# A change to a kernel

A Trainium2 kernel in raw Bass. Each change is traced through the code before it is run; then its result is given, and at the end why.

## The inputs

The reference program's inputs, by name, type and shape:

~~~text
L0_attn_x: float32 [2, 1024, 512]
L0_attn_Wu: float32 [512, 512]
L0_attn_bu: float32 [512]
L0_attn_Wv: float32 [512, 512]
L0_attn_bv: float32 [512]
L0_attn_Wg1: float32 [128, 512]
L0_attn_bg1: float32 [128]
L0_attn_Wg2: float32 [512, 128]
L0_attn_bg2: float32 [512]
L0_attn_conv_w: float32 [512, 1, 3]
L0_attn_conv_b: float32 [512]
L0_ffn_gate_weight: float32 [8, 512]
L0_ffn_wi: float32 [8, 512, 2048]
L0_ffn_wo: float32 [8, 2048, 512]
~~~

## The kernel

This version passes the check below. Parts that the changes do not touch are left out, as marked.

~~~python
from contextlib import ExitStack
import concourse.bass as bass
from concourse import mybir
ALU = mybir.AluOpType
ACT = mybir.ActivationFunctionType
F32 = mybir.dt.float32
F32R = mybir.dt.float32r
BF16 = mybir.dt.bfloat16
I32 = mybir.dt.int32
AX_X = mybir.AxisListType.X
P = 128
BATCH, SEQ, D = 2, 1024, 512
T = BATCH * SEQ
TILES = T // P
DC = D // P
E, INTER = 8, 2048
CAP = 320
SLOTS = E * CAP
CHUNKS = 3
ROWS = [128, 128, 64]
Q = E * CHUNKS
WIDTHS = (192, 240, 272, 288, 304, 320)
NARROW = 2
JOINT = WIDTHS[NARROW - 1]
PLACED = (240, 192, 272, 288, 304, 320)
SECOND = 256
assert JOINT <= SECOND and sorted(PLACED) == list(WIDTHS)
GROUP = 4
GROUPS = TILES // GROUP
GT = GROUP * P
BATCHES = 2
SPLIT = (8, 12)
HALF_B = (12, 14)
VISITED = (2, 6)
MOST = 12
PAIR = 2
PAIRED = TILES // PAIR
RING_T = 8
RING_P = RING_T // PAIR
LT = 4
NW = len(WIDTHS)
CODE = 3
PT = PAIR * P
STRIP = 32
UNIT = 512
UNITS = INTER // UNIT
PAIRS = INTER // 512
HALF = 256
STEPS = INTER // HALF
BLOCK = 256
WARM = 8
WARM_X1 = 14
WARM_RANKS = 7
WARM_LANES = 3
ICS = HALF // P
DH = D // 4
ROW1, WEIGHT, RSTD, SHIFT = range(4)
FACTS = 4
EPS = 1e-5
KB = 1024
def tiles_of(n, b):
    return slice(0, SPLIT[n]) if b == 0 else slice(SPLIT[n], TILES)
GATE0, BU0, BV0, BG20, CB0, BG10, CW0, SMALL = 0, 32, 36, 40, 44, 48, 49, 64
def build_kernel(nc, x, wuT, wvT, wg1T, wg2T, small_in, wi, wo, out):
# ... lines 65 to 67 left out
    x1 = nc.dram_tensor("x1", [T + SLOTS, D], F32, kind="Internal").ap()
    with ExitStack() as ctx:
        base = (nc.sbuf_base + 31) // 32 * 32
        top = [base]
        def at(name, shape, dt, offset):
            return nc.alloc_sbuf_tensor_at(name, shape, dt, offset=offset)
        def size(shape, dt):
            n = 2 if dt is BF16 else 4
            for s in shape[1:]:
                n *= s
            return (n + 31) // 32 * 32
        def put(name, shape, dt):
            t = at(name, shape, dt, top[0])
            top[0] += size(shape, dt)
            return t
        a_xt = top[0]
        xt = put("xt", [P, TILES, D], F32)
        a_xn = top[0]
        xn = put("xn", [P, TILES, D], F32)
        wu = [put(f"wu{k}", [P, DC, D], F32R) for k in "hl"]
        wv = [put(f"wv{k}", [P, DC, D], F32R) for k in "hl"]
# ... lines 89 to 126 left out
        one_col = put("one_col", [P, 1], F32)
        shared = top[0]
        raw_wi = [put(f"raw_wi{k}", [P, DC, UNIT], F32) for k in range(2)]
        raw_wo = [put(f"raw_wo{k}", [P, DC, UNIT], F32) for k in range(2)]
        wih = put("wih", [P, 2, DC, HALF], F32R)
        wil = put("wil", [P, 2, DC, HALF], F32R)
        woh = put("woh", [P, 2, ICS, D], F32R)
        wol = put("wol", [P, 2, ICS, D], F32R)
        a_gel = top[0]
        gel = put("gel", [P, 2, ICS, CAP], F32)
        ht = put("ht", [P, 2, ICS, 2, CAP], F32R)
        hth, htl = ht[:, :, :, 0, :], ht[:, :, :, 1, :]
        dth = put("dth", [P, DC, CAP], F32R)
        dtl = put("dtl", [P, DC, CAP], F32R)
        eoT = put("eoT", [P, DC, CAP], F32)
        ffn_top = top[0]
        rows = [at(f"rows{k}", [P, CHUNKS, D], F32, a_xt + 20 * KB + k * size([P, CHUNKS, D], F32)) for k in range(2)]
        dn = at("dn", [P, CHUNKS, D], F32, a_xn)
        raw_u = [at(f"raw_u{k}", [P, DC, D], F32, a_xt + 8 * KB * k) for k in range(2)]
        raw_g1 = at("raw_g1", [P, DC, DH], F32, a_xt + 16 * KB)
        raw_g2 = at("raw_g2", [P, D], F32, a_xt + 18 * KB)
        top[0] = shared
        xT = put("xT", [P, DC, SEQ + 2], F32)
        glh = put("glh", [P, 2, DC, GT], F32R)
        a_xTt = top[0]
        assert a_xTt >= shared + 32 * KB
        xTh = [put("xTh0", [P, DC, GT], F32R)]
        xTl = [put("xTl0", [P, DC, GT], F32R)]
        xTh += [put("xTh1", [P, DC, GT], F32R)]
        xTl += [put("xTl1", [P, DC, GT], F32R)]
        gll = put("gll", [P, 2, DC, GT], F32R)
        hid = put("hid", [P, GT], F32)
        hh = put("hh", [P, GT], F32R)
        hl = put("hl", [P, GT], F32R)
        gate = put("gate", [P, GT], F32)
        ug = put("ug", [P, GT], F32)
        vg = [put(f"vg{k}", [P, GT], F32) for k in range(2)]
        xTt = at("xTt", [P, RING_T, D], F32, a_xTt)
        lgT = put("lgT", [P, 2, PT], F32)
        sel = put("sel", [P, TILES, E], F32)
        ohb = put("ohb", [P, TILES, E], BF16)
        r8 = put("r8", [P, TILES, E], F32)
        t8 = put("t8", [P, 9, TILES], F32)
        a_batch = a_xTt + 4 * size([P, DC, GT // 2], F32)
        at_lane = at("at_lane", [P, TILES, P], F32, a_batch)
        at_place = at("at_place", [P, TILES, Q], F32, a_batch + size([P, TILES, P], F32))
        at_facts = at("at_facts", [P, TILES, FACTS, Q], F32, a_batch + size([P, TILES, P + Q], F32))
        assert max(top[0], ffn_top) <= nc.sbuf_usable_end, (top[0], ffn_top, nc.sbuf_usable_end)
        acc = [ctx.enter_context(nc.psum_tensor(f"acc{k}", [P, 512], F32)) for k in range(4)]
        psH = [ctx.enter_context(nc.psum_tensor(f"psH{k}", [P, 512], F32)) for k in range(2)]
        psT = [ctx.enter_context(nc.psum_tensor(f"psT{k}", [P, 512], F32)) for k in range(2)]
        ps_logitT = [acc[k][:, 0:PT] for k in (0, 1)]
        ps_logit = [acc[k][:, 0:MOST * E].rearrange("p (t e) -> p t e", e=E) for k in (2, 3)]
        ps_taken = acc[0][:, 0:E]
        ps_rank = [k[:, P:P + MOST * E].rearrange("p (t e) -> p t e", e=E) for k in (acc[2], psH[1])]
        ps_mean = acc[0][:, 0:E]
        ps_table = psH[0][:, 0:Q * FACTS].rearrange("p (f q) -> p q f", q=Q)
        def sem(name):
            return ctx.enter_context(nc.semaphore(name))
        class Layer:
            def __init__(self, n):
                self.var_done = sem(f"var_done{n}")
                self.rstd_done = sem(f"rstd_done{n}")
                self.xT_done = sem(f"xT_done{n}")
                self.xT_copied = sem(f"xT_copied{n}")
                self.logits_done = sem(f"logits_done{n}")
                self.lgT_copied = sem(f"lgT_copied{n}")
                self.folded = sem(f"folded{n}")
                self.diff_done = sem(f"diff_done{n}")
                self.exp_done = sem(f"exp_done{n}")
                self.oh_done = sem(f"oh_done{n}")
                self.rank_done = sem(f"rank_done{n}")
                self.rank_used = sem(f"rank_used{n}")
                self.taken_done = sem(f"taken_done{n}")
                self.place_done = sem(f"place_done{n}")
                self.lanes_done = sem(f"lanes_done{n}")
                self.facts_pool = sem(f"facts_pool{n}")
                self.facts_dve = sem(f"facts_dve{n}")
                self.tabled = sem(f"tabled{n}")
                self.src_set = sem(f"src_set{n}")
                self.now_set = sem(f"now_set{n}")
                self.dn_done = sem(f"dn_done{n}")
                self.wi_in = [sem(f"wi_in{n}_{k}") for k in range(2)]
                self.wo_in = [sem(f"wo_in{n}_{k}") for k in range(2)]
                self.wi_hi = sem(f"wi_hi{n}")
                self.wi_lo = sem(f"wi_lo{n}")
                self.wo_hi = sem(f"wo_hi{n}")
                self.wo_lo = sem(f"wo_lo{n}")
                self.h_ready = sem(f"h_ready{n}")
                self.gelu_done = sem(f"gelu_done{n}")
                self.ht_hi = sem(f"ht_hi{n}")
                self.ht_lo = sem(f"ht_lo{n}")
                self.mm2a_done = sem(f"mm2a_done{n}")
                self.acc_done = sem(f"acc_done{n}")
                self.eoT_sum = sem(f"eoT_sum{n}")
                self.eoT_copied = sem(f"eoT_copied{n}")
                self.tokT_done = sem(f"tokT_done{n}")
                self.dt_hi = sem(f"dt_hi{n}")
                self.dt_lo = sem(f"dt_lo{n}")
                self.outT_done = sem(f"outT_done{n}")
                self.out_dve = sem(f"out_dve{n}")
                self.kept = sem(f"kept{n}")
                self.res_out = sem(f"res_out{n}")
                self.last_T = sem(f"last_T{n}")
        layers = [Layer(0), Layer(1)]
        x_tile = [sem(f"x_tile{j}") for j in range(GROUP)]
        x_in = [sem(f"x_in{p}") for p in range(GROUP // PAIR, PAIRED)]
        small_loaded = sem("small_loaded")
        w_raw_in = sem("w_raw_in")
        uv_hi = sem("uv_hi")
        uv_lo = sem("uv_lo")
        g_hi = sem("g_hi")
        g_lo = sem("g_lo")
        pool_const = sem("pool_const")
        banks_set = sem("banks_set")
        fold_set = sem("fold_set")
        gates_set = sem("gates_set")
        gates_summed = sem("gates_summed")
        may_send = sem("may_send")
        gathered = [[sem(f"gathered{a}_{k}") for k in range(CHUNKS)] for a in range(2)]
        dve_seq = sem("dve_seq")
        x1_tile = [sem(f"x1_tile{j}") for j in range(GROUP)]
        x1_in = [sem(f"x1_in{g}") for g in range(1, GROUPS)]
        n_xn0 = sem("n_xn0")
        n_var = sem("n_var")
        n_rstd = sem("n_rstd")
        n_xn = sem("n_xn")
        n_T = sem("n_T")
        n_xT = sem("n_xT")
        n_pad = sem("n_pad")
        n_xTh = sem("n_xTh")
        n_xTd = sem("n_xTd")
        n_xTl = sem("n_xTl")
        p_ring = sem("p_ring")
        a_h = sem("a_h")
        d_hh = sem("d_hh")
        d_hl = sem("d_hl")
        a_gate = sem("a_gate")
        d_ug = sem("d_ug")
        d_vg = sem("d_vg")
        d_glob = sem("d_glob")
        a_glh = sem("a_glh")
        d_gll = sem("d_gll")
        a_conv = sem("a_conv")
        d_tap = sem("d_tap")
        d_conv = sem("d_conv")
        p_conv = sem("p_conv")
        d_addc = sem("d_addc")
        p_uv = sem("p_uv")
        d_addu = sem("d_addu")
        block = ctx.enter_context(nc.Block())
        TURNED = (acc[0], acc[1], psH[1], psH[0])
        HELD = [(2, psH[1]), (0, psT[0]), (1, psT[1])]
        RING = 1 + 3 * DC
        def i_first(g, c):
            return 1 + RING * g + 3 * c
        def i_gate(g, c):
            return i_first(g, c) + (g == 0 and c == 0)
        def i_u(g, c):
            return i_first(g, c) + (g > 0 or c > 0)
        def i_v(g, c):
            return i_first(g, c) + (3 if c == DC - 1 and g < GROUPS - 1 else 2)
        def i_h(g):
            return i_u(g - 1, DC - 1) + 1 if g else 0
        def convT(g, c):
            return xn[:, GROUP * g + c, :]
        @block.sync
        def _(sp):
            sp.dma_start(small[:, :], small_in).then_inc(small_loaded, 16)
            for j in (0, 2):
                sp.dma_start(xt[:, j, :], x_tiles[:, j, :]).then_inc(x_tile[j], 16)
            for p in range(GROUP // PAIR, PAIRED):
                q = slice(p * PAIR, (p + 1) * PAIR)
                sp.dma_start(xt[:, q, :], x_tiles[:, q, :]).then_inc(x_in[p - GROUP // PAIR], 16)
            def load_wi(s, e, u, k):
                sp.dma_start(raw_wi[k][:, :, :],
                             wi[bass.ds(e, 1), :, u * UNIT:(u + 1) * UNIT]
                             .rearrange("a (c p) i -> p (a c) i", p=P)).then_inc(s.wi_in[k], 16)
            def load_wo(s, e, u, k):
                sp.dma_start(raw_wo[k][:, :, :],
                             wo[bass.ds(e, 1), u * UNIT:(u + 1) * UNIT, :]
                             .rearrange("a (c p) d -> p (a c) d", p=P)).then_inc(s.wo_in[k], 16)
            for n, s in enumerate(layers):
                if n == 1:
                    def keep(g, s=s):
                        sp.wait_ge(d_addu, GROUP * (g + 1))
                        q = slice(g * GROUP, (g + 1) * GROUP)
                        sp.dma_start(out_tiles[:, q, :], xt[:, q, :]).then_inc(s.kept, 16)
                    keep(0)
                    keep(1)
                    sp.wait_ge(d_conv, DC * GROUPS)
                for k in range(2):
                    load_wi(s, 0, k, k)
                for k in range(2):
                    if n == 1:
                        sp.wait_ge(p_uv, GROUP * (GROUPS - 1 + k))
                    load_wo(s, 0, k, k)
                    if n == 1:
                        keep(2 + k)
                def ahead(e, k, s=s):
                    done = e * STEPS + 2 * (k + 1)
                    sp.wait_ge(s.wi_lo, done)
                    load_wi(s, e + (k + 2) // UNITS, (k + 2) % UNITS, k % 2)
                    sp.wait_ge(s.wo_lo, done)
                    load_wo(s, e + (k + 2) // UNITS, (k + 2) % UNITS, k % 2)
                for k in range(CHUNKS):
                    sp.wait_ge(gathered[0][k], 16 * (E // 2) * n + 16)
                for k in range(UNITS):
                    ahead(0, k)
                    if n == 0:
                        q = slice(k * T // UNITS, (k + 1) * T // UNITS)
                        sp.dma_start(x1[q, :], x_rows[q, :]).then_inc(s.kept, 16)
                if n == 0:
                    sp.wait_ge(s.xT_done, TILES)
                    sp.wait_ge(s.var_done, BATCHES)
                    sp.dma_start(raw_u[0][:, :, :], wuT.rearrange("(c p) r -> p c r", p=P)).then_inc(w_raw_in, 16)
                    sp.dma_start(raw_u[1][:, :, :], wvT.rearrange("(c p) r -> p c r", p=P)).then_inc(w_raw_in, 16)
                    sp.dma_start(raw_g1[:, :, :], wg1T.rearrange("(c p) r -> p c r", p=P)).then_inc(w_raw_in, 16)
                    sp.dma_start(raw_g2[:, :], wg2T).then_inc(w_raw_in, 16)
                with sp.Fori(1, E - 1) as e:
                    for k in range(UNITS):
                        ahead(e, k)
                for k in range(UNITS - 2):
                    ahead(E - 1, k)
                if n == 0:
                    sp.wait_ge(uv_lo, 2 * DC)
                    sp.wait_ge(g_lo, 2)
                    sp.wait_ge(s.res_out, 48 * E)
                    x1_tiles = x1[0:T, :].rearrange("(n p) d -> p n d", p=P)
                    for j in (0, 2):
                        sp.dma_start(xt[:, j, :], x1_tiles[:, j, :]).then_inc(x1_tile[j], 16)
                    for g in range(1, GROUPS):
                        q = slice(g * GROUP, (g + 1) * GROUP)
                        sp.dma_start(xt[:, q, :], x1_tiles[:, q, :]).then_inc(x1_in[g - 1], 16)
            sp.wait_ge(layers[1].res_out, 48 * E)
        @block.gpsimd
        def _(pool):
            pool.memset(ones[:, :], 1.0).then_inc(pool_const, 1)
            pool.memset(ident[:, :], 0.0).then_inc(pool_const, 1)
            pool.memset(tri[:, :], 1.0).then_inc(pool_const, 1)
            pool.memset(mean_w[:, :], 1.0 / D).then_inc(pool_const, 1)
            pool.memset(expo[:, :], -0.5).then_inc(pool_const, 1)
            pool.wait_ge(pool_const, 5)
            pool.affine_select(out=ident[:, :], in_=ident[:, :], compare_op=ALU.not_equal, fill=1.0,
                               base=0, pattern=[[-1, P]], channel_multiplier=1).then_inc(pool_const, 1)
            pool.affine_select(out=tri[:, :], in_=tri[:, :], compare_op=ALU.is_ge, fill=0.0,
                               base=0, pattern=[[1, P]], channel_multiplier=-1).then_inc(pool_const, 1)
            pool.iota(desc[:, :, :], [[0, MOST], [-1, E]], base=E, channel_multiplier=0,
                      allow_small_or_imprecise_dtypes=True).then_inc(pool_const, 1)
            pool.iota(facts[:, :, ROW1], [[P, TILES]], base=1, channel_multiplier=1,
                      allow_small_or_imprecise_dtypes=True).then_inc(pool_const, 1)
            pool.iota(lanes[:, :], [[1, P]], base=1, channel_multiplier=0,
                      allow_small_or_imprecise_dtypes=True).then_inc(pool_const, 1)
            pool.iota(places[:, :], [[1, Q]], base=-Q, channel_multiplier=0,
                      allow_small_or_imprecise_dtypes=True).then_inc(pool_const, 1)
            pool.iota(trash[:, :].rearrange("p (e k) -> p e k", e=E), [[CAP, E], [P, CHUNKS]], base=T,
                      channel_multiplier=1, allow_small_or_imprecise_dtypes=True).then_inc(pool_const, 1)
            for k, w in enumerate(WIDTHS[:-1]):
                ins = pool.memset(least[:, :, k:k + 1], float(w))
            ins.then_inc(pool_const, 1)
            def power(g, q, var_sem, rstd_sem):
                pool.wait_ge(var_sem, g + 1)
                pool.tensor_tensor(rstd[:, q], var[:, q], expo[:, q], ALU.pow).then_inc(rstd_sem, 1)
                pool.wait_ge(rstd_sem, 2 * g + 1)
                pool.tensor_tensor(shift[:, q], neg_mean[:, q], rstd[:, q], ALU.mult).then_inc(rstd_sem, 1)
            def spread_facts(b, s):
                pool.wait_ge(s.place_done, b + 1)
                q = tiles_of(layers.index(s), b)
                end = HALF_B[layers.index(s)] if b else q.stop
                for t in range(q.start, end, LT):
                    r = slice(t, min(t + LT, end))
                    each = [P, r.stop - r.start, FACTS, Q]
                    pool.tensor_tensor(at_facts[:, r], at_place[:, r, :].unsqueeze(2).to_broadcast(each),
                                       facts[:, r, :].unsqueeze(3).to_broadcast(each),
                                       ALU.mult).then_inc(s.facts_pool, 1)
            def gather(e, a, source, s):
                pool.wait_ge(s.src_set, e + 1)
                if not isinstance(e, int):
                    pool.sem_inc(may_send, 1)
                for k in range(CHUNKS):
                    pool.indirect_dma_start(rows[a][:, k, :], None, source,
                                            bass.IndirectOffsetOnAxis(ap=src_now[:, a, k:k + 1], axis=0)
                                            ).then_inc(gathered[a][k], 16)
            s0 = layers[0]
            for n, s in enumerate(layers):
                if n == 1:
                    pool.wait_ge(n_var, 1)
                    for c in (0, SEQ + 1):
                        pool.memset(xT[:, :, c:c + 1], 0.0).then_inc(n_pad, 1)
                    for g in range(GROUPS):
                        power(g, slice(g * GROUP, (g + 1) * GROUP), n_var, n_rstd)
                power(0, tiles_of(n, 0), s.var_done, s.rstd_done)
                if n == 0:
                    power(1, tiles_of(n, 1), s.var_done, s.rstd_done)
                spread_facts(0, s)
                if n == 1:
                    power(1, tiles_of(n, 1), s.var_done, s.rstd_done)
                spread_facts(1, s)
                source, target = ((x_rows, x1), (out[0:T, :], out))[n]
                if n == 1:
                    pool.wait_ge(s.kept, 16 * GROUPS)
# ... lines 428 to 444 left out
                with pool.Fori(0, E // 2 - 1) as h:
                    for a in range(2):
                        expert(2 * h + a, a, True)
                for a in range(2):
                    expert(E - 2 + a, a, False)
        @block.scalar
        def _(act):
            copy = ACT.Copy
            for j in (1, 3):
                act.dma_start(xt[:, j, :], x_tiles[:, j, :]).then_inc(x_tile[j], 16)
            for n, s in enumerate(layers):
                act.sem_inc(s.gelu_done, ICS)
                def norm(g, rstd_sem, xn_sem, tiles=GROUP):
                    act.wait_ge(rstd_sem, 2 * (g + 1))
                    for t in range(g * GROUP, g * GROUP + tiles):
                        ins = act.activation(xn[:, t, :], xt[:, t, :], ACT.Identity,
                                             bias=shift[:, t:t + 1], scale=rstd[:, t:t + 1])
                    ins.then_inc(xn_sem, 1)
                def copy_tiles(p, s=s):
                    if p >= RING_P:
                        act.wait_ge(s.logits_done, p - RING_P + 1)
                    for t in range(PAIR * p, PAIR * p + PAIR):
                        act.wait_ge(s.xT_done, t + 1)
                        act.activation(xTt[:, t % RING_T, :], psT[t % 2][:, :], copy).then_inc(s.xT_copied, 1)
                def copy_logits(p, s=s):
                    act.wait_ge(s.logits_done, p + 1)
                    if p >= 2:
                        act.wait_ge(s.folded, p - 1)
                    act.activation(lgT[:, p % 2, :], ps_logitT[p % 2], copy).then_inc(s.lgT_copied, 1)
                def exps(b, s=s):
                    act.wait_ge(s.diff_done, b + 1)
                    q = tiles_of(layers.index(s), b)
                    act.activation(sel[:, q], sel[:, q], ACT.Exp).then_inc(s.exp_done, 1)
# ... lines 478 to 503 left out
                def wi_split(e, step, s=s):
                    k = (step // 2) % 2
                    if step % 2 == 0:
                        act.wait_ge(s.wi_in[k], 32 * e + 16 * (step // 4 + 1))
                    act.wait_ge(s.h_ready, ICS * STEPS * e + ICS * (step + 1))
                    act.activation(wih[:, step % 2, :, :],
                                   raw_wi[k][:, :, (step % 2) * HALF:(step % 2 + 1) * HALF],
                                   copy).then_inc(s.wi_hi, 1)
                def wo_split(e, step, s=s):
                    k = (step // 2) % 2
                    if step % 2 == 0:
                        act.wait_ge(s.wo_in[k], 32 * e + 16 * (step // 4 + 1))
                        act.wait_ge(s.mm2a_done, PAIRS * e + step // 2 + 1)
                    else:
                        act.wait_ge(s.acc_done, DC * (PAIRS * e + step // 2 + 1))
                    act.activation(woh[:, step % 2, :, :],
                                   raw_wo[k][:, (step % 2) * ICS:(step % 2 + 1) * ICS, :],
                                   copy).then_inc(s.wo_hi, 1)
                def tokens(e, c, s=s):
                    act.wait_ge(s.tokT_done, DC * e + c + 1)
                    act.activation(dth[:, c, :], TURNED[c][:, 0:CAP], copy).then_inc(s.dt_hi, 1)
                base = 16 * (E // 2) * n
                def norm_rows(e, h, a, k, first=False, s=s, base=base):
                    act.wait_ge(s.now_set, e + 1)
                    act.wait_ge(gathered[a][k], base + 16 * h + 16)
                    if not first:
                        act.wait_ge(s.tokT_done, DC * e)
                    act.activation(dn[:, k, :], rows[a][:, k, :], ACT.Identity,
                                   bias=facts_now[:, a, k, SHIFT:SHIFT + 1],
                                   scale=facts_now[:, a, k, RSTD:RSTD + 1]).then_inc(s.dn_done, 1)
                wi_split(0, 0)
                wi_split(0, 1)
                for k in range(CHUNKS):
                    norm_rows(0, 0, 0, k, True)
                for c in range(DC):
                    tokens(0, c)
                wo_split(0, 0)
                def gelus(e, step, s=s):
                    act.wait_ge(s.ht_lo, STEPS * e + step + 1)
                    for j in range(ICS):
                        ic = ICS * step + j
                        act.wait_ge(s.h_ready, 2 * ICS + ICS * STEPS * e + ic + 1)
                        act.activation(gel[:, step % 2, j, :], psH[j][:, 0:CAP],
                                       ACT.Gelu).then_inc(s.gelu_done, 1)
                def mixer_weights(i):
                    if i == 0:
                        act.wait_ge(w_raw_in, 64)
                        act.activation(wg1[0][:, :, :], raw_g1[:, :, :], copy).then_inc(g_hi, 1)
                        act.activation(wg2[0][:, :], raw_g2[:, :], copy).then_inc(g_hi, 1)
                    for step in (2 * i, 2 * i + 1):
                        k, c = divmod(step, DC)
                        act.activation((wu, wv)[k][0][:, c, :], raw_u[k][:, c, :], copy).then_inc(uv_hi, 1)
# ... lines 556 to 582 left out
                expert(E // 2 - 1, 0, False)
                expert(E // 2 - 1, 1, True)
                if n == 1:
                    break
                nxt = layers[1]
                def place(g):
                    return 1 + (g % 2) * GT
                def round_xT(g, c):
                    act.activation(xTh[g % 2][:, c, :], xT[:, c, place(g):place(g) + GT], copy).then_inc(n_xTh, 1)
                def take_xT(g):
# ... lines 593 to 598 left out
                    for c in range(DC):
                        act.wait_ge(n_T, DC * g + c + 1)
                        act.activation(xT[:, c, place(g):place(g) + GT], psT[c % 2][:, :], copy).then_inc(n_xT, 1)
                        if g == 0 and c % 2 == 0:
                            act.wait_ge(n_xT, c + 1)
# ... lines 604 to 608 left out
                def conv_mid(g):
                    for c in range(DC):
                        act.activation(convT(g, c), xT[:, c, place(g):place(g) + GT], ACT.Identity,
                                       bias=small[:, CB0 + c:CB0 + c + 1],
                                       scale=small[:, CW0 + 3 * c + 1:CW0 + 3 * c + 2]).then_inc(a_conv, 1)
                def relu(g):
                    act.wait_ge(p_ring, i_h(g) + 1)
                    if g >= 1:
                        act.wait_ge(d_hl, g)
                    act.activation(hid[:, :], acc[i_h(g) % 4][:, :], ACT.Relu,
                                   bias=small[:, BG10:BG10 + 1]).then_inc(a_h, 1)
                def glob_hi(i):
                    g, c = divmod(i, DC)
                    act.wait_ge(d_glob, i + 1)
                    if g >= 2:
                        act.wait_ge(p_uv, GROUP * (g - 1))
                    act.activation(glh[:, g % 2, c, :], vg[c % 2][:, :], copy).then_inc(a_glh, 1)
# ... lines 626 to 662 left out
                glob_hi(DC * GROUPS - 1)
        @block.vector
        def _(dve):
            seq = [0]
            def then(ins):
                ins.then_inc(dve_seq, 1)
                seq[0] += 1
            def settle():
                dve.wait_ge(dve_seq, seq[0])
            def lo(out, full, hi):
                return dve.tensor_tensor(out, full, hi.bitcast(F32), ALU.subtract)
            def moments(g, var_sem, loaded):
                for j in range(GROUP):
                    if loaded and (j == 0 or loaded[j] is not loaded[j - 1]):
                        dve.wait_ge(loaded[j], 16)
                    then(dve.bn_stats(stats[:, j, :], xt[:, g * GROUP + j, :]))
                spread(g, var_sem)
            def spread(g, var_sem):
                q = slice(g * GROUP, (g + 1) * GROUP)
                settle()
                for j in range(GROUP):
                    then(dve.bn_aggr(mv[:, g * GROUP + j, :], stats[:, j, :]))
                settle()
                then(dve.tensor_scalar(neg_mean[:, q], mv[:, q, 0], -1.0, None, ALU.mult))
                settle()
                dve.tensor_scalar(var[:, q], mv[:, q, 1], EPS, None, ALU.add).then_inc(var_sem, 1)
            def norm_half(rstd_sem, xn0_sem):
                dve.wait_ge(rstd_sem, 1)
                for t in range(GROUP // 2, GROUP):
                    ins = dve.tensor_scalar(xn[:, t, :], xt[:, t, :], mv[:, t, 0:1], rstd[:, t:t + 1],
                                            ALU.subtract, ALU.mult)
                ins.then_inc(xn0_sem, 1)
            def tile_stats(t, loaded=None):
                if loaded:
                    dve.wait_ge(loaded, 16)
                then(dve.bn_stats(row_stats[:, t, :], xt[:, t, :]))
            def batch_moments(b, s):
                q = tiles_of(layers.index(s), b)
                settle()
                for t in range(q.start, q.stop):
                    then(dve.bn_aggr(mv[:, t, :], row_stats[:, t, :]))
                settle()
                then(dve.tensor_scalar(neg_mean[:, q], mv[:, q, 0], -1.0, None, ALU.mult))
                settle()
                dve.tensor_scalar(var[:, q], mv[:, q, 1], EPS, None, ALU.add).then_inc(s.var_done, 1)
# ... lines 708 to 755 left out
            def lane(u, s):
                q = slice(LT * u, LT * u + LT)
                dve.tensor_tensor(at_lane[:, q, :], lanes[:, :].unsqueeze(1).to_broadcast([P, LT, P]),
                                  t8[:, 5, q].unsqueeze(2).to_broadcast([P, LT, P]), ALU.is_equal
                                  ).then_inc(s.lanes_done, 1)
            def spread_facts(s):
                dve.wait_ge(s.place_done, BATCHES)
                r = slice(HALF_B[layers.index(s)], TILES)
                each = [P, r.stop - r.start, FACTS, Q]
                dve.tensor_tensor(at_facts[:, r], at_place[:, r, :].unsqueeze(2).to_broadcast(each),
                                  facts[:, r, :].unsqueeze(3).to_broadcast(each), ALU.mult).then_inc(s.facts_dve, 1)
# ... lines 767 to 819 left out
            for n, s in enumerate(layers):
# ... lines 821 to 846 left out
                def wi_split(e, step, s=s):
                    k = (step // 2) % 2
                    dve.wait_ge(s.wi_hi, STEPS * e + step + 1)
                    lo(wil[:, step % 2, :, :], raw_wi[k][:, :, (step % 2) * HALF:(step % 2 + 1) * HALF],
                       wih[:, step % 2, :, :]).then_inc(s.wi_lo, 1)
                def wo_split(e, step, s=s):
                    k = (step // 2) % 2
                    dve.wait_ge(s.wo_hi, STEPS * e + step + 1)
                    lo(wol[:, step % 2, :, :], raw_wo[k][:, (step % 2) * ICS:(step % 2 + 1) * ICS, :],
                       woh[:, step % 2, :, :]).then_inc(s.wo_lo, 1)
                def tokens(e, c, s=s):
                    dve.wait_ge(s.dt_hi, DC * e + c + 1)
                    lo(dtl[:, c, :], TURNED[c][:, 0:CAP], dth[:, c, :]).then_inc(s.dt_lo, 1)
                base = 16 * (E // 2) * n
                def stage(e, h, a, sources, s=s, base=base):
                    for k in range(CHUNKS):
                        dve.wait_ge(gathered[1 - a][k], base + 16 * h + 16 * a + 16)
                    q = bass.ds(CHUNKS * e + CHUNKS, CHUNKS)
                    dve.tensor_copy(dst_now[:, 1 - a, :], dst[:, q])
                    dve.tensor_copy(joint_now[:, 1 - a:2 - a], joint[:, bass.ds(e + 1, 1)])
                    dve.tensor_copy(facts_now[:, 1 - a], table[:, q, :]).then_inc(s.now_set, 1)
                    if sources:
                        dve.tensor_copy(src_now[:, a, :], src[:, bass.ds(CHUNKS * e + 2 * CHUNKS, CHUNKS)]
                                        ).then_inc(s.src_set, 1)
# ... lines 871 to 876 left out
                def hidden_split(e, step, s=s):
                    k = step % 2
                    dve.wait_ge(s.gelu_done, ICS + ICS * (STEPS * e + step + 1))
                    if k == 0:
                        dve.wait_ge(s.mm2a_done, PAIRS * e + step // 2 + 1)
                    else:
                        dve.wait_ge(s.acc_done, DC * (PAIRS * e + step // 2 + 1))
                    dve.tensor_copy(hth[:, k, :, :], gel[:, k, :, :]).then_inc(s.ht_hi, 1)
                    dve.wait_ge(s.ht_hi, STEPS * e + step + 1)
                    lo(htl[:, k, :, :], gel[:, k, :, :], hth[:, k, :, :]).then_inc(s.ht_lo, 1)
                def mixer_weights(i):
                    if i == 0:
                        dve.wait_ge(g_hi, 2)
                        lo(wg1[1][:, :, :], raw_g1[:, :, :], wg1[0][:, :, :]).then_inc(g_lo, 1)
                        lo(wg2[1][:, :], raw_g2[:, :], wg2[0][:, :]).then_inc(g_lo, 1)
                    for step in (2 * i, 2 * i + 1):
                        k, c = divmod(step, DC)
                        dve.wait_ge(uv_hi, step + 1)
                        w = (wu, wv)[k]
                        lo(w[1][:, c, :], raw_u[k][:, c, :], w[0][:, c, :]).then_inc(uv_lo, 1)
# ... lines 897 to 939 left out
                with dve.Fori(0, E // 2 - 1) as h:
                    for a in range(2):
                        expert(h, a, False, True)
                expert(E // 2 - 1, 0, False, False)
                expert(E // 2 - 1, 1, True, False)
                if n == 1:
                    break
                nxt = layers[1]
                def column(g):
                    return 1 + (g % 2) * GT
# ... lines 950 to 961 left out
                def split_h(g):
                    dve.wait_ge(a_h, g + 1)
                    dve.tensor_copy(hh[:, :], hid[:, :]).then_inc(d_hh, 1)
                    dve.wait_ge(d_hh, g + 1)
                    lo(hl[:, :], hid[:, :], hh[:, :]).then_inc(d_hl, 1)
                def glob_lo(i):
                    g, c = divmod(i, DC)
                    dve.wait_ge(a_glh, i + 1)
                    lo(gll[:, g % 2, c, :], vg[c % 2][:, :], glh[:, g % 2, c, :]).then_inc(d_gll, 1)
                def adds(w):
                    dve.wait_ge(p_conv, w + 1)
                    dve.tensor_tensor(xt[:, w, :], psT[w % 2][:, :], xt[:, w, :], ALU.add).then_inc(d_addc, 1)
                    dve.wait_ge(p_uv, w + 1)
                    dve.wait_ge(d_addc, w + 1)
                    dve.tensor_tensor(xt[:, w, :], psH[w % 2][:, :], xt[:, w, :], ALU.add).then_inc(d_addu, 1)
# ... lines 977 to 1015 left out
                def next_stats(w):
                    dve.wait_ge(d_addu, w + 1)
                    tile_stats(w)
# ... lines 1019 to 1059 left out
                lane(2, nxt)
        @block.tensor
        def _(pe):
            def product(out, lhs, rhs, first, last):
                (lh, ll), (rh, rl) = lhs, rhs
                pe.matmul(out, lh, rh, start=first, stop=False)
                pe.matmul(out, lh, rl, start=False, stop=False)
                return pe.matmul(out, ll, rh, start=False, stop=last)
            def onto(bank, w, lhs, both):
                lh, ll = lhs
                if w <= JOINT:
                    pe.matmul(bank.rearrange("p (r q) -> p r q", r=2)[:, :, 0:w], lh, both[:, :, 0:w],
                              start=False, stop=False, skip_group_check=True)
                else:
                    for r in range(2):
                        pe.matmul(bank[:, 0:w], lh, both[:, r, 0:w], start=False, stop=False, skip_group_check=True)
                return pe.matmul(bank[:, 0:w], ll, both[:, 0, 0:w], start=False, stop=False, skip_group_check=True)
            turned = []
            def turn_bank(freed_by, value):
                k = len(turned)
                if k >= 2:
                    pe.wait_ge(*turned[k - 2])
                turned.append((freed_by, value))
                return psT[k % 2]
            codes = pe.alloc_register("codes")
            width = pe.alloc_register("width")
# ... lines 1086 to 1088 left out
            def warm(times):
                for _ in range(times):
                    pe.matmul(psT[1][:, :], ones[:, :], ones[:, :].unsqueeze(1).to_broadcast([P, DC, P]),
                              start=True, stop=True)
            warm(WARM)
            pe.wait_ge(pool_const, 8)
            def gate_means():
                pe.wait_ge(small_loaded, 16)
                pe.wait_ge(banks_set, 2)
                for c in range(DC):
                    ins = pe.matmul(ps_mean, mean_w[:, :], small[:, GATE0 + c * E:GATE0 + (c + 1) * E],
                                    start=(c == 0), stop=(c == DC - 1))
                ins.then_inc(gates_summed, 1)
            for n, s in enumerate(layers):
# ... lines 1103 to 1117 left out
                def logits(p, s=s):
                    pe.wait_ge(s.xT_copied, PAIR * p + PAIR)
                    if p == 0:
                        if s is layers[0]:
                            pe.wait_ge(gates_set, 1)
                            pe.wait_ge(banks_set, 3)
                        else:
                            pe.wait_ge(d_vg, DC * GROUPS)
                    if p >= 2:
                        pe.wait_ge(s.lgT_copied, p - 1)
                    first = PAIR * p % RING_T
                    for c in range(DC):
                        strip = slice(c * STRIP, (c + 1) * STRIP)
                        ins = pe.matmul(ps_logitT[p % 2][strip, :], gates[:, c, :],
                                        xTt[:, first:first + PAIR, c * P:(c + 1) * P],
                                        start=True, stop=True, tile_position=(0, c * STRIP))
                    ins.then_inc(s.logits_done, 1)
                def folds(p, s=s, n=n):
                    pe.wait_ge(s.lgT_copied, p + 1)
                    if p == 0 and s is layers[0]:
                        pe.wait_ge(fold_set, 1)
                    b = int(PAIR * p >= SPLIT[n])
                    first = PAIR * p - tiles_of(n, b).start
                    for j in range(PAIR):
                        ins = pe.matmul(ps_logit[b][:, first + j, :], lgT[:, p % 2, j * P:(j + 1) * P], fold[:, :],
                                        start=True, stop=True)
                    ins.then_inc(s.folded, 1)
                def ranks(b, s=s, n=n):
                    q = tiles_of(n, b)
                    m = q.stop - q.start
                    to = ps_rank[b][:, 0:m, :]
                    pe.wait_ge(s.oh_done, b + 1)
                    pe.matmul(to, tri[:, :], ohb[:, q], start=(b == 0), stop=False)
                    for k in range(1, m):
                        ins = pe.matmul(to[:, k:, :], ones[:, :], ohb[:, q.start:q.stop - k, :],
                                        start=False, stop=(k == m - 1))
                    ins.then_inc(s.rank_done, 1)
                def earlier(s=s, n=n):
                    m = TILES - SPLIT[n]
                    pe.wait_ge(s.oh_done, 1)
                    pe.wait_ge(s.lgT_copied, PAIRED)
                    for t in range(SPLIT[n]):
                        pe.matmul(ps_rank[1][:, 0:m, :], ones[:, :], ohb[:, t, :].unsqueeze(1).to_broadcast([P, m, E]),
                                  start=(t == 0), stop=False)
                    for t in range(SPLIT[n]):
                        pe.matmul(ps_taken, ones[:, :], ohb[:, t, :], start=(t == 0), stop=False)
                def take_counts(s=s, n=n):
                    for t in range(SPLIT[n], TILES):
                        ins = pe.matmul(ps_taken, ones[:, :], ohb[:, t, :], start=False, stop=(t == TILES - 1))
                    ins.then_inc(s.rank_done, 1)
                def tabulate(first, end, s=s, n=n):
                    for t in range(first, end):
                        if t % LT == 0:
                            pe.wait_ge(s.lanes_done, t // LT + 1)
                        if t % LT == 0 and t < HALF_B[n]:
                            pe.wait_ge(s.facts_pool, t // LT + 1)
                        if t == HALF_B[n]:
                            pe.wait_ge(s.facts_dve, 1)
                        ins = pe.matmul(psH[0][:, 0:Q * FACTS], at_lane[:, t, :],
                                        at_facts[:, t].rearrange("p f q -> p (f q)"),
                                        start=(t == 0), stop=(t == TILES - 1))
                    if end == TILES:
                        ins.then_inc(s.tabled, 1)
                def peek(n=n):
                    done = visits[n]
                    if done:
                        w = PLACED[len(done) - 1]
                        done[-1] = nc.cur_bb
                        pe.br(f"visit_{w}_{n}").branch_hint(marks.pop())
                        nc.switch_bb(f"visited_{w}_{n}", parent=done[-1])
                    if len(done) < VISITED[n]:
                        done.append(None)
                        marks.append(pe.mark_branch_hint_location())
                if n == 0:
                    for p in range(PAIRED):
                        turn(p)
                        if p == 0:
                            gate_means()
                        if p == PAIRED - 1:
                            ranks(0)
                        if p >= 1:
                            logits(p - 1)
                        if p >= 2:
                            folds(p - 2)
                    logits(PAIRED - 1)
                    folds(PAIRED - 2)
                    folds(PAIRED - 1)
                earlier()
                if n == 1:
                    tabulate(0, LT)
                else:
                    warm(WARM_RANKS)
                ranks(1)
                take_counts()
                tabulate(LT * n, SPLIT[n])
                if n == 0:
                    warm(WARM_LANES)
                tabulate(SPLIT[n], TILES)
                for _ in range(3):
                    peek()
                def turn_tokens(e, chunks, s=s):
                    pe.wait_ge(s.dn_done, CHUNKS * e + CHUNKS)
                    for c in range(DC):
                        if c < 2:
                            pe.wait_ge(s.eoT_sum, DC * e + c + 1)
                        for k in range(chunks):
                            q = k * P
                            ins = pe.transpose(TURNED[c][:, q:q + P], dn[:, k, c * P:(c + 1) * P], ident[:, :])
                        ins.then_inc(s.tokT_done, 1)
                def clear_acc():
                    for c in range(DC):
                        pe.matmul(acc[c][:, 510:512], ones[:, :], nil[:, :], start=True, stop=True)
                def mm1(e, step, k, w, s=s):
                    pe.wait_ge(s.wi_lo, STEPS * e + step + 1)
                    for j in range(ICS):
                        pe.wait_ge(s.gelu_done, ICS * (STEPS * e + step) + j + 1)
                        if k == 0 and j == 0:
                            pe.wait_ge(s.dt_lo, DC * e + DC)
                        if k == 0 and j == 1:
                            pe.wait_ge(s.out_dve, 3 * e + 1)
                        for c in range(DC):
                            i = slice(j * P, (j + 1) * P)
                            ins = product(psH[j][:, 0:w], (wih[:, k, c, i], wil[:, k, c, i]),
                                          (dth[:, c, 0:w], dtl[:, c, 0:w]), c == 0, c == DC - 1)
                        ins.then_inc(s.h_ready, 1)
                def mm2(e, step, k, w, s=s):
                    pe.wait_ge(s.wo_lo, STEPS * e + step + 1)
                    pe.wait_ge(s.ht_lo, 2 + STEPS * e + step + 1)
                    for c in range(DC):
                        for j in range(ICS):
                            d = slice(c * P, (c + 1) * P)
                            ins = onto(acc[c][:, :], w, (woh[:, k, j, d], wol[:, k, j, d]), ht[:, k, j])
                        if k == 1:
                            ins.then_inc(s.acc_done, 1)
                    if k == 0:
                        ins.then_inc(s.mm2a_done, 1)
                def turn_out(e, s=s):
                    pe.wait_ge(s.out_dve, 3 * e)
                    for c in range(DC):
                        pe.wait_ge(s.eoT_sum, DC * e + c + 1)
                        for k, bank in HELD[1:]:
                            q, m = k * P, ROWS[k]
                            pe.transpose(bank[0:m, c * P:(c + 1) * P], eoT[:, c, q:q + m], ident[:, :])
                def turn_rest(s=s):
                    k, bank = HELD[0]
                    q, m = k * P, ROWS[k]
                    for c in range(DC):
                        ins = pe.transpose(bank[0:m, c * P:(c + 1) * P], eoT[:, c, q:q + m], ident[:, :])
                    ins.then_inc(s.outT_done, 1)
                def turn_last(s=s):
                    pe.wait_ge(s.out_dve, 3 * E)
                    for c in range(DC):
                        pe.wait_ge(s.eoT_sum, DC * E + c + 1)
                        for k, bank in HELD:
                            q, m = k * P, ROWS[k]
                            ins = pe.transpose(bank[0:m, c * P:(c + 1) * P], eoT[:, c, q:q + m], ident[:, :])
                            if c == DC - 1:
                                ins.then_inc(s.last_T, 1)
                def expert(e, w, s=s):
                    pe.wait_ge(s.dt_lo, DC * e + 3)
                    clear_acc()
                    turn_rest()
                    with pe.Fori(0, PAIRS) as i:
                        mm1(e, 2 * i, 0, w)
                        mm1(e, 2 * i + 1, 1, w)
                        mm2(e, 2 * i, 0, w)
                        mm2(e, 2 * i + 1, 1, w)
                def dispatch(what, ks, n=n):
                    pe.br(f"{what}_test_{ks[0]}_{n}")
                    for k in ks:
                        w = WIDTHS[k]
                        with nc.body(f"{what}_test_{k}_{n}", valid_engines=[pe.engine]):
                            if k < ks[-1]:
                                pe.br_lt(width, k + 1, on_true=f"run_{w}_{n}", on_false=f"{what}_test_{k + 1}_{n}")
                            else:
                                pe.br(f"run_{w}_{n}")
                pe.wait_ge(s.taken_done, 1)
                pe.reg_load(codes, code[0:1, 0:1])
                pe.wait_ge(s.wi_lo, 1)
                pe.addr_align(BLOCK, offset=BLOCK - 2, max_nops=0)
                with pe.Fori(0, E) as e:
                    pe.reg_alu(width, codes, 2 ** CODE - 1, ALU.bitwise_and)
                    pe.reg_alu(codes, codes, CODE, ALU.logical_shift_right)
                    head = nc.cur_bb
                    pe.br_lt(width, NARROW, on_true=f"narrow_{n}", on_false=f"wide_{n}")
                    for what, chunks, ks in (("narrow", CHUNKS - 1, range(NARROW)), ("wide", CHUNKS, range(NARROW, NW))):
                        with nc.body(f"{what}_{n}", parent=head, valid_engines=[pe.engine]):
                            turn_tokens(e, chunks)
                            turn_out(e)
                            dispatch(what, ks)
                    nc.switch_bb(f"join_{n}", parent=head)
                turn_last()
                pe.addr_align(BLOCK, offset=BLOCK - 1, max_nops=0)
                pe.br(f"done_{n}")
                over_bb = nc.cur_bb
                for k, w in enumerate(PLACED):
                    with nc.body(f"run_{w}_{n}", parent=head, valid_engines=[pe.engine]):
                        expert(e, w)
                        pe.br(f"join_{n}")
                    if k >= VISITED[n]:
                        continue
                    with nc.body(f"visit_{w}_{n}", parent=visits[n][k], valid_engines=[pe.engine]):
                        pe.addr_align(BLOCK, offset=BLOCK - 1, max_nops=0)
                        pe.br(f"visited_{w}_{n}")
                nc.switch_bb(f"done_{n}", parent=over_bb)
                if n == 1:
                    break
                used = []
                def bank(freed_by, value):
                    u = len(used)
                    if u >= 4:
                        pe.wait_ge(*used[u - 4])
                    used.append((freed_by, value))
                    return acc[u % 4][:, :]
                turned.clear()
                def turn_group(g):
                    pe.wait_ge(n_xn, g + 1)
                    if g == 0:
                        pe.wait_ge(n_xn0, 1)
                    for c in range(DC):
                        to = turn_bank(n_xT, DC * g + c + 1)
                        for j in range(GROUP):
                            ins = pe.transpose(to[:, j * P:(j + 1) * P],
                                               xn[:, GROUP * g + j, c * P:(c + 1) * P], ident[:, :])
                        ins.then_inc(n_T, 1)
                def turn_conv(g, j):
                    if j == 0:
                        pe.wait_ge(d_conv, DC * (g + 1))
                    to = turn_bank(d_addc, GROUP * g + j + 1)
                    for c in range(DC):
                        ins = pe.transpose(to[:, c * P:(c + 1) * P], convT(g, c)[:, j * P:(j + 1) * P],
                                           ident[:, :])
                    ins.then_inc(p_conv, 1)
                def times_wu(g, j):
                    w = GROUP * g + j
                    a = g % 2
                    if j == 0:
                        pe.wait_ge(d_gll, DC * (g + 1))
                    if w >= 2:
                        pe.wait_ge(d_addu, w - 1)
                    q = slice(j * P, (j + 1) * P)
                    for c in range(DC):
                        ins = product(psH[j % 2][:, :], (glh[:, a, c, q], gll[:, a, c, q]),
                                      (wu[0][:, c, :], wu[1][:, c, :]), c == 0, c == DC - 1)
                    ins.then_inc(p_uv, 1)
                def hidden(g):
                    a = g % 2
                    to = bank(a_h, g + 1)
                    for c in range(DC):
                        pe.wait_ge(n_xTl, DC * g + c + 1)
                        ins = product(to, (wg1[0][:, c, :], wg1[1][:, c, :]), (xTh[a][:, c, :], xTl[a][:, c, :]),
                                      c == 0, c == DC - 1)
                    ins.then_inc(p_ring, 1)
                def projection(g, w, c, freed_by):
                    a = g % 2
                    to = bank(freed_by, DC * g + c + 1)
                    r = slice(c * P, (c + 1) * P)
                    for k in range(DC):
                        ins = product(to, (w[0][:, k, r], w[1][:, k, r]), (xTh[a][:, k, :], xTl[a][:, k, :]),
                                      k == 0, k == DC - 1)
                    ins.then_inc(p_ring, 1)
                nxt = layers[1]
                pe.wait_ge(x1_tile[0], 16)
                warm(WARM_X1)
                turn_group(0)
                pe.wait_ge(g_lo, 2)
                pe.wait_ge(uv_lo, 2 * DC)
                hidden(0)
                for g in range(GROUPS):
                    more = g + 1 < GROUPS
                    for c in range(DC):
                        if g == 0 and c == 0:
                            projection(g, wu, c, d_ug)
                        if c == 0:
                            pe.wait_ge(d_hl, g + 1)
                        to = bank(a_gate, DC * g + c + 1)
                        r = slice(c * P, (c + 1) * P)
                        product(to, (wg2[0][:, r], wg2[1][:, r]), (hh[:, :], hl[:, :]), True, True).then_inc(p_ring, 1)
                        if g > 0 or c > 0:
                            projection(g, wu, c, d_ug)
                        if c == DC - 1 and more:
                            hidden(g + 1)
                        projection(g, wv, c, d_vg)
                        if not more and c == 0:
                            turn(0, nxt)
                        if c == 2:
                            if more:
                                turn_group(g + 1)
                            else:
                                for p in (1, 2, 3):
                                    turn(p, nxt)
                        if g >= 1:
                            turn_conv(g - 1, c)
                            times_wu(g - 1, c)
                logits(0, nxt)
                logits(1, nxt)
                turn(4, nxt)
                logits(2, nxt)
                logits(3, nxt)
                folds(0, nxt, 1)
                folds(1, nxt, 1)
                turn(5, nxt)
# ... lines 1420 to 1438 left out
def kernel(L0_attn_x, L0_attn_Wu, L0_attn_bu, L0_attn_Wv, L0_attn_bv, L0_attn_Wg1, L0_attn_bg1, L0_attn_Wg2,
# ... lines 1440 to 1443 left out
    def cols(v):
        v = np.asarray(v).reshape(np.shape(v)[0] // P, P, -1)
        return v.transpose(1, 0, 2).reshape(P, -1)
# ... lines 1447 to 1466 left out
    for name, a in arrays.items():
        a = np.ascontiguousarray(a)
        sent[f"in_{name}"] = a
        args.append(nc.dram_tensor(f"in_{name}", a.shape, mybir.dt.from_np(a.dtype), kind="ExternalInput").ap())
    out = nc.dram_tensor("out_x", (T + SLOTS, D), F32, kind="ExternalOutput").ap()
# ... lines 1472 to 1474 left out
~~~

## The check

Each version is built for the chip and then run in the instruction-level simulator with its race detector on. The run must end, and the outputs must be finite and agree with the reference within bounds. A version can fail by a data race, a semaphore race, a deadlock, NaN or inf, wrong values, a read of memory that it has not written, or a refusal by the build. The simulator fills memory that was never written with NaN and refuses most reads of bytes that still belong to an earlier tile. The race detector takes semaphore waits and drains, with what follows from them, as order. Queue order serves between TensorE's matmuls and transposes, except in the row-tile case below; on another engine it does not order a compute instruction's write after an earlier compute instruction's read, whatever the distance. It also counts as data races, when nothing orders them, two engines on one PSUM bank and 32-partition quadrant, reads included; two matmuls from different row tiles of one tiling mode into one bank and quadrant; and two Pool instructions in which different Q7 cores both read or both write the same 16 partitions, the cores being counted from each operand's start partition. A wait on an engine's compute instruction covers its earlier compute instructions. Most reads of SBUF or PSUM bytes last written under another tensor's name are refused, padding included.

## Change 1, to the kernel above

~~~diff
--- before.py
+++ after.py
@@ -1266,6 +1266,10 @@
                     ins.then_inc(s.outT_done, 1)
                 def turn_last(s=s):
                     pe.wait_ge(s.out_dve, 3 * E)
+                    for g in range(2):
+                        pe.matmul(psT[0][g * 64:g * 64 + 64, :], xn[:, 0, 0:64], xn[:, 0, :], start=True, stop=True, tile_position=(0, 64 * g))
+                    for g in range(4):
+                        pe.matmul(psT[1][g * 32:g * 32 + 32, :], xn[:, 0, 0:32], xn[:, 0, :], start=True, stop=True, tile_position=(0, 32 * g))
                     for c in range(DC):
                         pe.wait_ge(s.eoT_sum, DC * E + c + 1)
                         for k, bank in HELD:
~~~

### Trace

1. The diff has one hunk, in `turn_last` on TensorE, after `pe.wait_ge(s.out_dve, 3 * E)`. It adds two matmuls into `psT[0]`, on partitions 0-63 and 64-127, at tile positions (0,0) and (0,64). It adds four more into `psT[1]`, on 32-partition strips, at tile positions (0,0), (0,32), (0,64) and (0,96). All six read `xn[:, 0, 0:64]` or `xn[:, 0, 0:32]` as stationary operand and `xn[:, 0, :]` as moving operand. No semaphore, shape or allocation changes. `turn_last()` runs once per layer, so the six run twice.

2. Shapes and tiles. `xn` is F32 `[P, TILES, D]`, so the moving operand is 128 partitions by 512 columns, and the fp32 output fills exactly one 2 KiB bank. Contraction covers 128 rows. With g = 0, 1 the output has 64 partitions, starting at 0 and 64. With g = 0..3 it has 32 partitions, starting at 0, 32, 64 and 96. The Trainium skill's TensorE page says the column tile comes from the output's start partition; each position given equals that start. Stationary widths 64 and 32 match the output heights. The geometry raises no objection.

3. Could the six matmuls collide in PSUM with one another? Every tile position has row 0, so they are all one row tile with different column tiles, on disjoint quadrants: `psT[0]` gets quadrants 0-1 then 2-3, and `psT[1]` gets one quadrant each. The row-tile conflict needs different row tiles. This closes.

4. Could they collide with another engine on `psT`? In `turn_out(e)` the banks `psT[0]` and `psT[1]` receive the transposes of the previous expert's output, after `pe.wait_ge(s.out_dve, 3 * e)`. The readers of these banks are in `expert` of the other engines, left out. The existing transposes of `turn_last` write the same two banks behind `out_dve >= 3 * E` plus `eoT_sum >= DC * E + c + 1`. The new ones have only the first wait. With three increments per expert, after the three that seed the count, 24 is the end of seven rounds of evacuation. The printed lines do not show the readers, so a missing order here can neither be shown nor excluded; no race is established.

5. Does the junk survive in the banks? After the new matmuls, the loop over c = 0..3 transposes into `bank[0:m, c * P:(c + 1) * P]` with m = 128 for both `psT[0]` (k = 0) and `psT[1]` (k = 1). Four blocks of 128 columns on 128 partitions cover all 512 columns. The product itself is overwritten in each bank before `last_T` is raised for that bank, so it does not reach `out` as a value.

6. Who last wrote the bytes that `xn[:, 0, :]` names? `a_xn = top[0]` is taken just before `xn = put("xn", ...)`, so `xn` starts at `a_xn`. Tile 0 is bytes 0 to 2047 from there in each partition. `dn = at("dn", [P, CHUNKS, D], F32, a_xn)` starts at the same byte and covers 3 * 512 * 4 = 6144 bytes. Hence `dn[:, 0, :]` and `xn[:, 0, :]` are the same 2048 bytes under two names.

7. Trace of the writes in layer 0. ScalarE's `norm_rows(0, 0, 0, k, True)` for k = 0, 1, 2 executes `act.activation(dn[:, k, :], rows[a][:, k, :], ACT.Identity, ...)` with `dn_done` incremented. Before each expert's `turn_tokens`, TensorE waits `dn_done >= CHUNKS * e + CHUNKS`: 3 at e = 0, 15 at e = 4, 24 at e = 7. So when the loop ends and `turn_last` starts, chunk 0 of `dn` has been written for all eight experts, and TensorE has already waited for the last. That also orders the new read after the write, so the new read is no race against `dn`.

8. Does anything write `xn[:, 0, :]` under its own name between the last `dn` write and this read? The printed writers are `norm` on ScalarE and `norm_half` on VectorE (the latter for t = 2, 3), and `convT(g, c)` names slices of `xn` for the mixer. In layer 0 these belong to the mixer, whose calls follow `if n == 1: break` after the expert loop; TensorE's first use, `turn_group(0)`, comes after `turn_last()`. The mixer needs `x1`, which `sp.wait_ge(s.res_out, 48 * E)` holds back until the experts' results, `turn_last` included, are stored. So no `xn` write comes in between.

9. The first added matmul in layer 0 therefore reads 2048 bytes per partition last written under `dn`. The check refuses such a read. Even apart from that, no printed line of layer 0 writes `xn` before it. In layer 1 the same holds, as `dn` is rewritten there after the mixer.

10. Weighing: the PSUM evacuation order in step 4 is only unproved, while the read through the stale name is met on every schedule at the first new matmul of layer 0. The effect of the larger code on `addr_align` before `done_` is not settled by the Trainium skill and gives no finding. The forecast is a refused read of bytes that hold another tensor's data.

Verdict before the run: it reads memory that it has not written, or goes out of bounds (chance of passing: 4 in 100).

### Result

The version read memory that it had not written, or went out of bounds.

~~~text
RuntimeError: Attempt to read data for sbuf tensor xn_50 (id: 7) accessed memory that's potentially conflicting with
  - dn_110 (line 73, 
~~~

## Trying a fix

Steps 6 to 9 found this fault: `xn_50` is the name read by the new matmuls, and `dn_110`, cut off after line 73, is the owner of those bytes. One repair that keeps these bytes as operands reads through `dn` in all six matmuls, the last four included.

~~~diff
--- before.py
+++ after.py
@@ -1268,7 +1268,7 @@
                     pe.wait_ge(s.out_dve, 3 * E)
                     for g in range(2):
-                        pe.matmul(psT[0][g * 64:g * 64 + 64, :], xn[:, 0, 0:64], xn[:, 0, :], start=True, stop=True, tile_position=(0, 64 * g))
+                        pe.matmul(psT[0][g * 64:g * 64 + 64, :], dn[:, 0, 0:64], dn[:, 0, :], start=True, stop=True, tile_position=(0, 64 * g))
                     for g in range(4):
-                        pe.matmul(psT[1][g * 32:g * 32 + 32, :], xn[:, 0, 0:32], xn[:, 0, :], start=True, stop=True, tile_position=(0, 32 * g))
+                        pe.matmul(psT[1][g * 32:g * 32 + 32, :], dn[:, 0, 0:32], dn[:, 0, :], start=True, stop=True, tile_position=(0, 32 * g))
                     for c in range(DC):
                         pe.wait_ge(s.eoT_sum, DC * E + c + 1)
~~~

Chunk 0 of `dn` is written for every expert, and TensorE has waited for `dn_done` at 24 before `turn_last`. Shapes, instruction count and semaphores stay as they were. The mixer's later `xn` writes follow `res_out`, which likely rests on `last_T`, raised after the new reads. The remaining risk is a hidden race on `psT`; `out_dve >= 3 * E` likely covers its last readers, and the transposes overwrite all 512 columns. Chance of passing: 90 in 100.

The patched version passed the check.

The run confirms that reading through `dn` passes the check with all six matmuls kept, though the patched version was not run on a chip. Address, shape and dtype are those of the `xn` slices, so the matmuls read the same bytes as before. The patch corrects the name and thereby only quiets the check; it gives up nothing. Reading through `dn` is not the only repair: operands from another tensor whose bytes were last written under its own name would meet the same rule. The forecast's `last_T` and `psT` readers lean on left-out lines.

## Why change 1 failed

The deciding rule is the check's: most reads of bytes last written under another tensor's name are refused, those of these matmuls' operands included. Before the change, `turn_tokens` read these bytes as `dn`, the name under which `norm_rows` writes them, and `turn_last` read only `eoT` and `ident`.

By the code a chip would likely be unharmed (not run): the reads come after the last `dn` write, and the later transposes cover all 512 columns and 128 partitions of `psT[0]` and `psT[1]`. The code that evacuates those banks is left out, but `turn_out` reuses them behind the same kind of `out_dve` wait.

The trace in hindsight. The forecast of the trace was right, and by the true cause; steps 6 to 9 decided it and hold. Step 4 rested on left-out readers of `psT` and rightly claimed no race: the patched version keeps all six writes to those banks, and its run reported none. It also built and ran with the added matmuls ahead of `addr_align`, so the doubt of step 10 brought no failure there.

To carry over. When an added instruction reads an existing tensor, find every tensor whose bytes overlap the bytes read, at the same offset or not, and check under which name those bytes were last written at that point, even if the result is then overwritten.
